# A change to a kernel

A Trainium2 kernel in Tile for eight cores. Each change is traced through the code before it is run; then its result is given, and at the end why.

## The inputs

From the reference program:

~~~python
kernel_name = 'mk_seq_preln_d1_jaxref_r8_a76617'
~~~

The reference program's inputs, by name, type and shape, before any split over the cores:

~~~text
L0_attn_x: bfloat16 [8, 512, 128]
L0_attn_Wq: bfloat16 [128, 128]
L0_attn_bq: bfloat16 [128]
L0_attn_Wk: bfloat16 [128, 128]
L0_attn_bk: bfloat16 [128]
L0_attn_Wv: bfloat16 [128, 128]
L0_attn_bv: bfloat16 [128]
L0_attn_Wo: bfloat16 [128, 128]
L0_attn_bo: bfloat16 [128]
L0_attn_head_mask: bfloat16 [16]
L0_ffn_Wfc_s: bfloat16 [128, 512]
L0_ffn_bfc_s: bfloat16 [512]
L0_ffn_Wproj_s: bfloat16 [512, 128]
L0_ffn_bproj_s: bfloat16 [128]
L0_ffn_Wr: bfloat16 [128, 8]
L0_ffn_Wfc: bfloat16 [8, 128, 512]
L0_ffn_bfc: bfloat16 [8, 512]
L0_ffn_Wproj: bfloat16 [8, 512, 128]
L0_ffn_bproj: bfloat16 [8, 128]
~~~

## The kernel

This version passes the check below.

~~~python
import concourse.bass as bass
import concourse.tile as tile
from concourse import mybir
import numpy as np
import ml_dtypes
from concourse.masks import make_identity
_N_CORES = 8
F32 = mybir.dt.float32
BF16 = mybir.dt.bfloat16
I32 = mybir.dt.int32
U32 = mybir.dt.uint32
ALU = mybir.AluOpType
ACT = mybir.ActivationFunctionType
PSUM = bass.MemoryType.PSUM
H, D, C = 16, 8, 128
T = 512
NT = 4
E = 8
NE = E + 1
HID = 512
EPS = 1e-5
SCALE = 1.0 / (8.0 ** 0.5)
SHIFT = 72.0 / SCALE
Z_LO, Z_HI, Z_FLOOR = 4e-31, 3e36, 1e-34
K_LO = -80.0 / SCALE
(O_INDK, O_INDQ, O_PERM, O_GM, O_BC, O_SEL, O_HS, O_EIO, O_RM) = (
    0, 512, 1024, 1152, 1156, 1164, 1168, 1184, 1192)
N_CONST = 1196
def _constants():
    p = np.arange(128)
    a = np.zeros((128, N_CONST), np.float32)
    h, d = p // 8, p % 8
    g, j = h // 4, h % 4
    r = p % 32
    a[p, O_INDK + 128 * g + 32 * j + 8] = -0.5
    a[p, O_INDQ + 128 * g + 32 * j + 9] = -0.5
    a[p, O_PERM + 32 * j + d] = 1.0
    for k in range(4):
        a[g == k, O_GM + k] = 1.0
        a[p == 32 * k + 8, O_SEL + k] = -1.0
    a[r == 9, O_BC : O_BC + 4] = 1.0
    a[r == 8, O_BC + 4 : O_BC + 8] = 1.0
    a[r == 9, O_BC + 4 : O_BC + 8] = SHIFT
    a[p, O_HS + h] = 1.0
    a[r < 8, O_RM] = 1.0
    a[:, O_EIO : O_EIO + 8] = np.arange(8)
    return a.astype(ml_dtypes.bfloat16)
def input_shard_spec():
    return {"L0_attn_x": (("core_a", "core_b", "hbm"), None, None)}
def kernel(tc, ins, outs):
    nc = tc.nc
    out = outs[0][:, :, :]
    ins = {k: v[tuple(slice(None) for _ in v.shape)] for k, v in ins.items()}
    x = ins["L0_attn_x"]
    Wfc, Wproj = ins["L0_ffn_Wfc"], ins["L0_ffn_Wproj"]
    consts_t = nc.inline_tensor(_constants(), name="consts_t")
    consts = consts_t[:, :]
    with (
        tc.tile_pool(name="const", bufs=1) as cst,
        tc.tile_pool(name="work", bufs=1) as wk,
        tc.tile_pool(name="ptile", bufs=7) as pp,
        tc.tile_pool(name="htile", bufs=6) as hp,
        tc.tile_pool(name="small", bufs=2) as sm,
        tc.tile_pool(name="ps", bufs=1, space=PSUM) as psP,
    ):
        last = [None]
        def mm(*args, **kw):
            last[0] = nc.tensor.matmul(*args, **kw)
        def transpose(*args):
            last[0] = nc.tensor.transpose(*args)
        def behind(fn, *args):
            with tc.issue_after(last[0].ins):
                fn(*args)
        count = [0]
        def ps(shape, dt, bank):
            count[0] += 1
            return psP.tile(shape, dt, name=f"ps{count[0]}", offset=2048 * bank)
        zero = cst.tile([128, T], BF16, name="zero")
        nc.vector.memset(zero[:], 0.0)
        mhalf = cst.tile([128, NT], F32, name="mhalf")
        nc.vector.memset(mhalf[:], -0.5)
        kz = cst.tile([128, H, T], BF16, name="kz")
        nc.vector.memset(kz[:, 0:4, :], 0.0)
        identt = cst.tile([128, 128], BF16, name="ident")
        make_identity(nc, identt[:])
        ident = identt[:]
        x_sb = cst.tile([128, NT, C], BF16, name="x_sb")
        nc.sync.dma_start(out=x_sb[:], in_=x[0].rearrange("(p n) c -> p n c", n=NT))
        wnat = cst.tile([128, 4, C], BF16, name="wnat")
        nc.scalar.dma_start(out=wnat[:, 1, :], in_=ins["L0_attn_Wk"][:, :])
        nc.sync.dma_start(out=wnat[:, 0, :], in_=ins["L0_attn_Wq"][:, :])
        cb = cst.tile([128, N_CONST], BF16, name="cb")
        bqk = cst.tile([128, 2], BF16, name="bqk")
        nc.scalar.dma_start(out=bqk[:, 0:1], in_=ins["L0_attn_bk"].rearrange("(p o) -> p o", o=1))
        nc.sync.dma_start(out=bqk[:, 1:2], in_=ins["L0_attn_bq"].rearrange("(p o) -> p o", o=1))
        nc.scalar.dma_start(out=cb[:], in_=consts)
        nc.sync.dma_start(out=wnat[:, 2, :], in_=ins["L0_attn_Wv"][:, :])
        bv_b = cst.tile([128, C], BF16, name="bv_b")
        nc.sync.dma_start(out=bv_b[:], in_=ins["L0_attn_bv"].partition_broadcast(128))
        nc.sync.dma_start(out=wnat[:, 3, :], in_=ins["L0_attn_Wo"][:, :])
        bo_b = cst.tile([128, C], BF16, name="bo_b")
        nc.sync.dma_start(out=bo_b[:], in_=ins["L0_attn_bo"].partition_broadcast(128))
        hm = cst.tile([128, H], BF16, name="hm")
        nc.sync.dma_start(out=hm[:], in_=ins["L0_attn_head_mask"].partition_broadcast(128))
        wfc = cst.tile([128, NE, HID], BF16, name="wfc")
        w0b = cst.tile([128, NE, HID], BF16, name="w0b")
        wpj = cst.tile([128, NE, 4, C], BF16, name="wpj")
        wr = cst.tile([128, E], BF16, name="wr")
        wr0 = cst.tile([128, E], BF16, name="wr0")
        bpj = cst.tile([128, C], BF16, name="bpj")
        nc.gpsimd.memset(bpj[:], 0.0)
        nc.sync.dma_start(out=wr[:], in_=ins["L0_ffn_Wr"][:, :])
        nc.sync.dma_start(out=wr0[:], in_=ins["L0_ffn_Wr"][0, :].partition_broadcast(128))
        nc.sync.dma_start(out=bpj[0:E, :], in_=ins["L0_ffn_bproj"][:, :])
        nc.sync.dma_start(out=bpj[E:NE, :], in_=ins["L0_ffn_bproj_s"].rearrange("(o c) -> o c", o=1))
        nc.sync.dma_start(out=wfc[:, 0, :], in_=ins["L0_ffn_Wfc_s"][:, :])
        nc.sync.dma_start(out=wfc[:, 1:NE, :], in_=Wfc.rearrange("e c h -> c e h"))
        nc.sync.dma_start(out=w0b[:, 0, :], in_=ins["L0_ffn_Wfc_s"][0, :].partition_broadcast(128))
        nc.sync.dma_start(out=w0b[:, 1:NE, :], in_=Wfc[:, 0, :].partition_broadcast(128))
        nc.sync.dma_start(
            out=wpj[:, 0, :, :], in_=ins["L0_ffn_Wproj_s"].rearrange("(p j) c -> p j c", j=4)
        )
        nc.sync.dma_start(
            out=wpj[:, 1:NE, :, :], in_=Wproj.rearrange("e (p j) c -> p e j c", j=4)
        )
        wpad = cst.tile([128, 2, H, 32], BF16, name="wpad")
        nc.gpsimd.memset(wpad[:, 1], 0.0)
        nc.gpsimd.memset(wpad[:, 0], 0.0)
        ones = cst.tile([128, 128], BF16, name="ones")
        nc.gpsimd.memset(ones[:], 1.0)
        warm = ps([128, T], F32, 3)
        for i in range(6):
            nc.tensor.matmul(warm[:], lhsT=zero[:, 0:128], rhs=zero[:], start=True, stop=True)
        xh = wk.tile([128, NT, C], BF16, name="xh")
        xT = wk.tile([128, T], BF16, name="xT")
        wT = cst.tile([128, 4, C], BF16, name="wT")
        bqkf = cst.tile([128, 2], F32, name="bqkf")
        bmask = cst.tile([128, 2, 4], BF16, name="bmask")
        bias0 = wk.tile([128, 2, 4], F32, name="bias0")
        def ln_stats(src, n, tagn):
            st = sm.tile([128, n, 6], F32, name="st" + tagn)
            mv = sm.tile([128, n, 2], F32, name="mv" + tagn)
            for i in range(n):
                nc.vector.bn_stats(st[:, i, :], src[:, i, :])
            for i in range(n):
                nc.vector.bn_aggr(mv[:, i, :], st[:, i, :])
            rstd = sm.tile([128, n], F32, name="rstd" + tagn)
            nc.gpsimd.tensor_scalar(rstd[:], mv[:, :, 1], EPS, None, ALU.add)
            pw_inst = nc.gpsimd.tensor_tensor(rstd[:], rstd[:], mhalf[:, 0:n], ALU.pow)
            return mv, rstd, pw_inst
        def ln_apply(dst, src, n, stats):
            mv, rstd, _ = stats
            for i in range(n):
                nc.vector.tensor_scalar(
                    dst[:, i, :], src[:, i, :], mv[:, i, 0:1], rstd[:, i : i + 1], ALU.subtract, ALU.mult
                )
        def wtrans(idx, bank):
            pw = ps([128, len(idx), C], BF16, bank)
            for k, i in enumerate(idx):
                nc.tensor.transpose(pw[:, k, :], wnat[:, i, :], ident)
            return pw
        def xtrans(hf):
            px = ps([128, 2, C], BF16, 4 + hf)
            for k in range(2):
                nc.tensor.transpose(px[:, k, :], xh[:, 2 * hf + k, :], ident)
            nc.vector.tensor_copy(xT[:, 256 * hf : 256 * hf + 256], px[:].rearrange("p n c -> p (n c)"))
        lna = ln_stats(x_sb[:, 0:2, :], 2, "a")
        with tc.issue_after(lna[2].ins):
            lnb = ln_stats(x_sb[:, 2:4, :], 2, "b")
        pow_b = lnb[2]
        ln_apply(xh[:, 0:2, :], x_sb[:, 0:2, :], 2, lna)
        pw = wtrans((1, 0), 7)
        warm2 = ps([128, T], F32, 3)
        for i in range(10):
            nc.tensor.matmul(warm2[:, 0:256], lhsT=zero[:, 0:128], rhs=zero[:, 0:256], start=True, stop=True)
        nc.scalar.activation(wT[:, 0:2, :], pw[:], ACT.Copy)
        with tc.issue_after(pow_b.ins):
            nc.gpsimd.tensor_copy(bqkf[:], bqk[:])
        nc.scalar.activation(wpad[:, 0:2, :, 0:8], wT[:, 0:2, :].rearrange("c w (h d) -> c w h d", d=D), ACT.Copy)
        xtrans(0)
        ln_apply(xh[:, 2:4, :], x_sb[:, 2:4, :], 2, lnb)
        for i in range(2):
            bm_inst = nc.gpsimd.tensor_scalar(
                bmask[:, i, :], cb[:, O_GM : O_GM + 4], bqkf[:, i : i + 1], None, ALU.mult
            )
        def biases():
            pb0 = ps([128, 8], F32, 6)
            nc.tensor.matmul(
                pb0[:], lhsT=cb[:, O_PERM : O_PERM + 128], rhs=bmask[:].rearrange("p a b -> p (a b)"),
                start=True, stop=True,
            )
            nc.vector.tensor_tensor(
                bias0[:].rearrange("p a b -> p (a b)"), pb0[:], cb[:, O_BC : O_BC + 8], ALU.add
            )
        qT = wk.tile([128, 4, T], BF16, name="qT")
        kT = wk.tile([128, 4, T], BF16, name="kT")
        sq = [wk.tile([128, 2, 256], BF16, name=f"sq{hf}") for hf in range(2)]
        def padded(dst, w, g, cols, first):
            lw = wpad[:, w, 4 * g : 4 * g + 4, :].rearrange("c h d -> c (h d)")
            mm(dst, lhsT=lw, rhs=xT[:, cols], start=first, stop=False, skip_group_check=True)
        def aug(dst, w, g, hf, last):
            o_ = (O_INDK, O_INDQ)[w] + 128 * g
            nc.tensor.matmul(dst, lhsT=cb[:, o_ : o_ + 128], rhs=sq[hf][:, w, :], start=False, stop=last,
                             skip_group_check=True)
        def evac(w, g, cols, src, eng):
            dst = (kT, qT)[w][:, g, cols]
            b = bias0[:, w, g : g + 1]
            if eng is nc.scalar:
                return nc.scalar.activation(dst, src, ACT.Identity, bias=b, scale=1.0)
            return eng.tensor_scalar(dst, src, b, None, ALU.add)
        with tc.issue_after(bm_inst.ins):
            for g in range(1, 4):
                kz_inst = nc.gpsimd.memset(kz[:, 4 * g : 4 * g + 4, :], 0.0)
        def first_half(hf):
            cols = slice(256 * hf, 256 * hf + 256)
            pk = []
            for w in range(2):
                qk = ps([128, 256], F32, 4 * hf + w)
                nc.tensor.matmul(qk[:], lhsT=wT[:, w, :], rhs=xT[:, cols], start=True, stop=True)
                nc.scalar.activation(
                    sq[hf][:, w, :], qk[:], ACT.Square, bias=bqkf[:, w : w + 1], scale=1.0
                )
            for w in range(2):
                pk.append(ps([128, 256], F32, (2, 6)[hf] + w))
                padded(pk[w][:], w, 0, cols, True)
            if hf == 0:
                with tc.issue_after(last[0].ins):
                    biases()
            for w in range(2):
                aug(pk[w][:], w, 0, hf, True)
                ev = evac(w, 0, cols, pk[w][:], nc.scalar if (hf == 0 and w == 1) else nc.vector)
                if w == 0:
                    spread(0, cols, [nc.vector] * 4)
            return ev
        spread_inst = [None]
        def spread(g, cols, engs):
            for j in range(4):
                rows = slice(32 * j, 32 * j + 32)
                spread_inst[0] = engs[j].tensor_copy(kz[rows, 4 * g + j, cols], kT[rows, g, cols])
        xtrans(1)
        ev0 = first_half(0)
        with tc.issue_after(ev0.ins):
            first_half(1)
        full = slice(0, T)
        def qkgroup(g):
            for w in range(2):
                pk = ps([128, T], F32, 6 + w)
                padded(pk[:], w, g, full, True)
                for hf in range(2):
                    aug(pk[:, 256 * hf : 256 * hf + 256], w, g, hf, hf == 1)
                evac(w, g, full, pk[:], nc.vector)
            spread(g, full, [nc.vector] * 4)
        v_aug = cst.tile([128, NT, H, 10], BF16, name="v_aug")
        v_sb = wk.tile([128, NT, C], BF16, name="v_sb")
        kmin = wk.tile([128, 4], F32, name="kmin")
        kms = wk.tile([128, 4, 4], BF16, name="kms")
        wkey = wk.tile([128, 4, NT, 4], F32, name="wkey")
        sel = cb[:, O_SEL : O_SEL + 4]
        def values():
            pw2 = wtrans((2, 3), 6)
            nc.vector.tensor_copy(wT[:, 2:4, :], pw2[:])
            pv = ps([128, NT, C], F32, 7)
            for n in range(NT):
                nc.tensor.matmul(
                    pv[:, n, :], lhsT=xT[:, n * 128 : (n + 1) * 128], rhs=wT[:, 2, :], start=True, stop=True
                )
            nc.vector.tensor_tensor(
                v_sb[:], pv[:], bv_b[:].unsqueeze(1).to_broadcast([128, NT, C]), ALU.add
            )
        def weights(gs):
            n = len(gs)
            pkw = ps([128, n, NT, 4], F32, 7)
            for i, g in enumerate(gs):
                nc.vector.tensor_reduce(kmin[:, g : g + 1], kT[:, g, :], mybir.AxisListType.X, ALU.min)
                nc.vector.tensor_scalar(kms[:, g, :], sel, kmin[:, g : g + 1], -1.0, ALU.mult, ALU.mult)
                nc.tensor.matmul(
                    pkw[:, i], lhsT=ones[:], rhs=kms[:, g, :].unsqueeze(1).to_broadcast([128, NT, 4]),
                    start=(i == 0), stop=False, skip_group_check=True,
                )
                for kt in range(NT):
                    nc.tensor.matmul(
                        pkw[:, i, kt, :], lhsT=kT[:, g, kt * 128 : (kt + 1) * 128], rhs=sel,
                        start=False, stop=(i == n - 1 and kt == NT - 1), skip_group_check=True,
                    )
            g0 = gs[0]
            nc.scalar.activation(wkey[:, g0 : g0 + n], pkw[:], ACT.Exp, scale=SCALE)
            for g in gs:
                nc.vector.tensor_tensor(
                    v_aug[:, :, 4 * g : 4 * g + 4, 0:8],
                    v_sb[:, :, 32 * g : 32 * g + 32].rearrange("p n (h d) -> p n h d", d=D),
                    wkey[:, g].unsqueeze(3).to_broadcast([128, NT, 4, D]),
                    ALU.mult,
                )
                nc.vector.tensor_copy(v_aug[:, :, 4 * g : 4 * g + 4, 8], wkey[:, g])
        def fold():
            with tc.issue_after(kz_inst.ins):
                nc.gpsimd.tensor_tensor(wr[:], wr[:], wr0[:], ALU.subtract)
                for e in range(NE):
                    nc.gpsimd.tensor_tensor(wfc[:, e, :], wfc[:, e, :], w0b[:, e, :], ALU.subtract)
            nc.sync.dma_start(out=wfc[0:1, 0, :], in_=ins["L0_ffn_bfc_s"].rearrange("(o h) -> o h", o=1))
            nc.sync.dma_start(
                out=wfc[0:1, 1:NE, :], in_=ins["L0_ffn_bfc"].rearrange("(o e) h -> o e h", o=1)
            )
        pieces = [(0, (0, 1)), (1, (0,)), (1, (1,))]
        mine = [wk.tile([128, len(q), C], BF16, name=f"mine{i}") for i, (_, q) in enumerate(pieces)]
        every = [wk.tile([128, 8, len(q) * C], BF16, name=f"every{i}") for i, (_, q) in enumerate(pieces)]
        state = [dict() for _ in range(2)]
        slot = [0]
        def sexp(hf, m, jp, kp, tag="p"):
            q0 = hf * 256
            s = ps([128, 4, 256], F32, 2 * (slot[0] % 3))
            slot[0] += 1
            for k2 in range(2):
                for b in range(2):
                    j = 2 * jp + b
                    kt = 2 * kp + k2
                    nc.tensor.matmul(
                        s[:, 2 * b + k2, :],
                        lhsT=kz[:, 4 * m + j, kt * 128 : (kt + 1) * 128],
                        rhs=qT[:, m, q0 : q0 + 256],
                        start=True,
                        stop=True,
                    )
            if tag == "p":
                p = pp.tile([128, 4, 256], BF16, name="p", tag="p")
            else:
                p = wk.tile([128, 4, 256], BF16, name=tag)
            nc.scalar.activation(p[:], s[:], ACT.Exp, scale=SCALE)
            return p
        def pvmul(hf, m, jp, kp, p):
            if "o" not in state[hf]:
                state[hf]["o"] = ps([128, 2, H, 9], F32, 6)
            o = state[hf]["o"]
            for b in range(2):
                h = 4 * m + 2 * jp + b
                for k2 in range(2):
                    for qt in range(2):
                        nc.tensor.matmul(
                            o[:, qt, h, :],
                            lhsT=p[:, 2 * b + k2, qt * 128 : (qt + 1) * 128],
                            rhs=v_aug[:, 2 * kp + k2, h, 0:9],
                            start=m == 0 and jp == 0 and kp == 0 and b == 0 and k2 == 0 and qt == 0,
                            stop=m == 3 and jp == 1 and kp == 1 and b == 1 and k2 == 1 and qt == 1,
                            skip_group_check=True,
                        )
        def attention(hf, m0, m1):
            for m in range(m0, m1):
                for jp in range(2):
                    for kp in range(2):
                        pvmul(hf, m, jp, kp, sexp(hf, m, jp, kp))
        gbf = [cst.tile([128, 2, C], BF16, name=f"gbf{hf}") for hf in range(2)]
        with tc.issue_after(kz_inst.ins):
            for hf in range(2):
                nc.gpsimd.memset(gbf[hf][:], 0.0)
                nc.gpsimd.memset(gbf[hf][:, :, E : E + 1], 1.0)
        sfx = [""]
        okc = wk.tile([128, 3], F32, name="okc")
        kok = wk.tile([128, 4], F32, name="kok")
        one4 = cst.tile([128, 4], F32, name="one4")
        nc.gpsimd.memset(one4[:], 1.0)
        flag = wk.tile([128, 16], BF16, name="flag")
        flags = wk.tile([128, 8, 16], BF16, name="flags")
        def check_rows():
            nc.vector.scalar_tensor_tensor(
                kok[:], kmin[:], K_LO, one4[:], ALU.is_ge, ALU.mult, accum_out=okc[:, 2:3]
            )
            okn = sm.tile([128, 1], F32, name="okn")
            nc.vector.tensor_reduce(okn[:], okc[:], mybir.AxisListType.X, ALU.add)
            bad = sm.tile([128, 1], BF16, name="bad")
            nc.vector.tensor_scalar(bad[:], okn[:], -1.0, float(4 * H + 4), ALU.mult, ALU.add)
            pf = ps([128, 1], F32, 7)
            mm(pf[:], lhsT=ones[:], rhs=bad[:], start=True, stop=True)
            nc.vector.tensor_scalar(flag[:], pf[:].to_broadcast([128, 16]), 1.0, None, ALU.min)
        def chain(hf):
            o = state[hf]["o"]
            zc = sm.tile([128, 2, H], F32, name="zc")
            nc.vector.tensor_scalar(zc[:], o[:, :, :, 8], Z_FLOOR, None, ALU.max)
            rz = sm.tile([128, 2, H], F32, name="rz")
            nc.vector.reciprocal(rz[:], zc[:])
            on = sm.tile([128, 2, H, D], BF16, name="on")
            for qt in range(2):
                nc.vector.tensor_tensor(
                    on[:, qt],
                    o[:, qt, :, 0:8],
                    rz[:, qt, :].unsqueeze(2).to_broadcast([128, H, D]),
                    ALU.mult,
                )
            yield
            zt = sm.tile([128, 2, H], F32, name="zt")
            nc.vector.tensor_scalar(zt[:], zc[:], Z_HI, None, ALU.is_le)
            nc.vector.scalar_tensor_tensor(
                zt[:], zc[:], Z_LO, zt[:], ALU.is_ge, ALU.mult, accum_out=okc[:, hf : hf + 1]
            )
            yield from finish(hf, on)
        def finish(hf, on):
            po = ps([128, 2, C], BF16, 7)
            for qt in range(2):
                transpose(po[:, qt, :], on[:, qt].rearrange("p h d -> p (h d)"), ident)
            oT = sm.tile([128, 2, C], BF16, name="oT")
            nc.vector.tensor_copy(oT[:], po[:])
            yield
            pa = ps([128, 2, C], F32, 7)
            for qt in range(2):
                mm(pa[:, qt, :], lhsT=oT[:, qt, :], rhs=woT[:], start=True, stop=True)
            acc = wk.tile([128, 2, C], F32, name=f"acc{hf}{sfx[0]}")
            nc.vector.tensor_tensor(acc[:], pa[:], xb[:, 2 * hf : 2 * hf + 2, :], ALU.add)
            x2 = sm.tile([128, 2, C], BF16, name="x2")
            nc.vector.memset(x2[:, :, 0:1], 1.0)
            ln_apply(x2[:, :, 1:], acc[:, :, 1:], 2, ln_stats(acc, 2, "c"))
            yield
            p2 = ps([128, 2, C], BF16, 7)
            for qt in range(2):
                transpose(p2[:, qt, :], x2[:, qt, :], ident)
            x2T = wk.tile([128, 256], BF16, name=f"x2T{hf}{sfx[0]}")
            nc.vector.tensor_copy(x2T[:], p2[:].rearrange("p a c -> p (a c)"))
            state[hf].update(acc=acc, x2T=x2T)
            yield
            pl = ps([128, 2, E], F32, 7)
            for qt in range(2):
                mm(
                    pl[:, qt, :], lhsT=x2T[:, qt * 128 : (qt + 1) * 128], rhs=wr[:], start=True, stop=True
                )
            mx = sm.tile([128, 2, 8], F32, name="mx")
            ix = sm.tile([128, 2, 8], U32, name="ix")
            for qt in range(2):
                nc.vector.max(mx[:, qt, :], pl[:, qt, :])
            df = sm.tile([128, 2], F32, name="df")
            nc.vector.tensor_tensor(df[:], mx[:, :, 0], mx[:, :, 1], ALU.subtract)
            th = sm.tile([128, 2], F32, name="th")
            nc.scalar.activation(th[:], df[:], ACT.Tanh, scale=0.5)
            for qt in range(2):
                nc.vector.max_index(ix[:, qt, :], mx[:, qt, :], pl[:, qt, :])
            ixf = sm.tile([128, 2, 2], F32, name="ixf")
            nc.vector.tensor_copy(ixf[:], ix[:, :, 0:2])
            eq = sm.tile([128, 2, 2, E], F32, name="eq")
            nc.vector.tensor_tensor(
                eq[:],
                cb[:, O_EIO : O_EIO + E].unsqueeze(1).unsqueeze(1).to_broadcast([128, 2, 2, E]),
                ixf[:].unsqueeze(3).to_broadcast([128, 2, 2, E]),
                ALU.is_equal,
            )
            w12 = sm.tile([128, 2, 2], F32, name="w12")
            nc.vector.tensor_scalar(w12[:, :, 0], th[:], 0.5, 0.5, ALU.mult, ALU.add)
            nc.vector.tensor_scalar(w12[:, :, 1], th[:], -0.5, 0.5, ALU.mult, ALU.add)
            nc.vector.tensor_tensor(eq[:], eq[:], w12[:].unsqueeze(3).to_broadcast([128, 2, 2, E]), ALU.mult)
            gate = wk.tile([128, 2, E], F32, name=f"gate{hf}{sfx[0]}")
            nc.vector.tensor_tensor(gate[:], eq[:, :, 0, :], eq[:, :, 1, :], ALU.add)
            nc.vector.tensor_copy(gbf[hf][:, :, 0:E], gate[:])
            yield
            pg = ps([128, 2, C], BF16, 7)
            for qt in range(2):
                transpose(pg[:, qt, :], gbf[hf][:, qt, :], ident)
            gT = wk.tile([128, 2, C], BF16, name=f"gT{hf}{sfx[0]}")
            nc.vector.tensor_copy(gT[:], pg[:])
            yield
            pb = ps([128, 2, C], F32, 7)
            for qt in range(2):
                mm(pb[:, qt, :], lhsT=gT[:, qt, :], rhs=bpj[:], start=True, stop=True)
            acc = state[hf]["acc"]
            nc.vector.tensor_tensor(acc[:], pb[:], acc[:], ALU.add)
            state[hf].update(gate=gate)
        fslot = [0]
        def fc(unit):
            pc, e, js = unit
            hf, qts = pieces[pc]
            w = 128 * len(qts)
            x2T = state[hf]["x2T"][:, 128 * qts[0] : 128 * qts[0] + w]
            f = ps([128, len(js), w], F32, fslot[0] % 4)
            fslot[0] += 1
            wv = wfc[:, e, :].rearrange("c (p j) -> c j p", j=4)
            for i, j in enumerate(js):
                mm(f[:, i, :], lhsT=wv[:, j, :], rhs=x2T, start=True, stop=True)
            h = hp.tile([128, len(js), w], BF16, name="h", tag="h")
            nc.scalar.activation(h[:], f[:], ACT.Gelu_apprx_tanh)
            hs[unit] = h
        pslot = [0]
        hs = {}
        def proj(unit):
            pc, e, js = unit
            hf, qts = pieces[pc]
            h = hs[unit]
            acc, gate = state[hf]["acc"], state[hf].get("gate")
            if js[0] == 0:
                hs["pr"] = ps([128, len(qts), C], F32, 4 + pslot[0] % 3)
                pslot[0] += 1
            pr = hs["pr"]
            for k in range(len(qts)):
                for i, j in enumerate(js):
                    mm(
                        pr[:, k, :],
                        lhsT=h[:, i, k * 128 : (k + 1) * 128],
                        rhs=wpj[:, e, j, :],
                        start=(j == 0 and k == 0),
                        stop=(j == 3 and k == len(qts) - 1),
                        skip_group_check=True,
                    )
            if js[-1] != 3:
                return
            for k, qt in enumerate(qts):
                dst = mine[pc][:, k, :] if e == NE - 1 else acc[:, qt, :]
                if e == 0:
                    nc.vector.tensor_tensor(dst, pr[:, k, :], acc[:, qt, :], ALU.add)
                else:
                    nc.vector.scalar_tensor_tensor(
                        dst, pr[:, k, :], gate[:, qt, e - 1 : e], acc[:, qt, :], ALU.mult, ALU.add
                    )
        woT = cst.tile([128, C], BF16, name="woT")
        hmx = cst.tile([128, 1], F32, name="hmx")
        hsel = cst.tile([128, H], F32, name="hsel")
        order = [(jp, kp) for kp in range(2) for jp in range(2)]
        psa = [sexp(0, 0, jp, kp) for jp, kp in order]
        qkgroup(1)
        psb = [sexp(1, 0, jp, kp, tag=f"pb{jp}{kp}") for jp, kp in order]
        values()
        weights((0,))
        qkgroup(2)
        qkgroup(3)
        weights((1, 2, 3))
        for (jp, kp), p in zip(order, psa):
            pvmul(0, 0, jp, kp, p)
        xb = wk.tile([128, NT, C], F32, name="xb")
        with tc.issue_after(kz_inst.ins):
            nc.gpsimd.tensor_tensor(xb[:], x_sb[:], bo_b[:].unsqueeze(1).to_broadcast([128, NT, C]), ALU.add)
        with tc.issue_after(spread_inst[0].ins):
            nc.vector.scalar_tensor_tensor(
                hsel[:], hm[:], 1.0, cb[:, O_HS : O_HS + H], ALU.mult, ALU.mult, accum_out=hmx[:]
            )
        nc.vector.tensor_scalar(woT[:], wT[:, 3, :], hmx[:], None, ALU.mult)
        fold()
        attention(0, 1, 4)
        for _ in chain(0):
            pass
        for (jp, kp), p in zip(order, psb):
            pvmul(1, 0, jp, kp, p)
        attention(1, 1, 4)
        units = [(0, e, js) for e in range(NE) for js in ((0, 1), (2, 3))]
        units += [(pc, e, (0, 1, 2, 3)) for pc in (1, 2) for e in range(NE)]
        step = chain(1)
        next(step)
        fc(units[0])
        for unit in units[1:4]:
            behind(fc, unit)
        for _ in range(2):
            behind(next, step)
        chain_at = (7, 9, 14, 16)
        for i, unit in enumerate(units):
            if i in chain_at:
                behind(next, step, None)
            if i == 11:
                behind(check_rows)
            behind(proj, unit)
            if i + 4 < len(units):
                behind(fc, units[i + 4])
        ov = out.rearrange("r (p n) c -> p r (n c)", n=NT)
        def exchange(cc):
            for i in range(len(pieces)):
                cc.remote_dma_broadcast_einops(
                    every[i][:],
                    mine[i][:].rearrange("p n c -> p (n c)"),
                    remote_sem=cc.sems[i],
                    repeat="R p f -> S p R f",
                )
            for i in range(len(pieces)):
                cc.wait_inc(cc.sems[i], 16, acquire=[every[i][:]])
        def store():
            for i, (hf, qts) in enumerate(pieces):
                n = 2 * hf + qts[0]
                nc.sync.dma_start(out=ov[:, :, C * n : C * (n + len(qts))], in_=every[i][:])
        with tc.collective(
            replica_groups=[list(range(8))],
            shared_outs=[e[:] for e in every] + [flags[:]],
            sems=len(pieces) + 1,
        ) as cc:
            cc.remote_dma_broadcast_einops(
                flags[:], flag[:], remote_sem=cc.sems[len(pieces)], repeat="R p f -> S p R f"
            )
            cc.wait_inc(cc.sems[len(pieces)], 16, acquire=[flags[:]])
            exchange(cc)
        nbad = wk.tile([1, 1], F32, name="nbad")
        nc.vector.tensor_reduce(nbad[:], flags[0:1, :, 0], mybir.AxisListType.X, ALU.add)
        nbadi = wk.tile([1, 1], I32, name="nbadi")
        nc.vector.tensor_copy(nbadi[:], nbad[:])
        store()
        again = nc.values_load(nbadi[0:1, 0:1], min_val=0, max_val=8)
        with tc.If(again > 0):
            sfx[0] = "s"
            kzr = wk.tile([128, T], BF16, name="kzr")
            rmk = wk.tile([128, 1], F32, name="rmk")
            nc.vector.tensor_copy(rmk[:], cb[:, O_RM : O_RM + 1])
            ons = [wk.tile([128, 2, H, D], BF16, name=f"ons{hf}") for hf in range(2)]
            nsl = 0
            for h in range(H):
                nc.vector.tensor_scalar(kzr[:], kz[:, h, :], rmk[:], None, ALU.mult)
                for n in range(NT):
                    b = 2 * (nsl % 2)
                    nsl += 1
                    sc = ps([128, T], F32, b)
                    nc.tensor.matmul(
                        sc[:], lhsT=qT[:, h // 4, n * 128 : (n + 1) * 128], rhs=kzr[:], start=True, stop=True
                    )
                    m = sm.tile([128, 2], F32, name="rowmax")
                    nc.vector.tensor_reduce(m[:, 0:1], sc[:], mybir.AxisListType.X, ALU.max)
                    nc.vector.tensor_scalar(m[:, 1:2], m[:, 0:1], -SCALE, None, ALU.mult)
                    pe = sm.tile([128, T], BF16, name="pexp")
                    zs = sm.tile([128, 2], F32, name="zsum")
                    nc.scalar.activation(
                        pe[:], sc[:], ACT.Exp, bias=m[:, 1:2], scale=SCALE, accum_out=zs[:, 0:1]
                    )
                    pt = ps([128, NT, 128], BF16, b + 1)
                    for k in range(NT):
                        nc.tensor.transpose(pt[:, k, :], pe[:, k * 128 : (k + 1) * 128], ident)
                    pts = sm.tile([128, NT, 128], BF16, name="ptsb")
                    nc.vector.tensor_copy(pts[:], pt[:])
                    ot = ps([128, D], F32, 4 + nsl % 2)
                    for k in range(NT):
                        nc.tensor.matmul(
                            ot[:], lhsT=pts[:, k, :], rhs=v_sb[:, k, D * h : D * h + D],
                            start=(k == 0), stop=(k == NT - 1),
                        )
                    nc.vector.reciprocal(zs[:, 1:2], zs[:, 0:1])
                    nc.vector.tensor_scalar(ons[n // 2][:, n % 2, h, :], ot[:], zs[:, 1:2], None, ALU.mult)
            for hf in range(2):
                for _ in finish(hf, ons[hf]):
                    pass
            for unit in units:
                fc(unit)
                proj(unit)
            with tc.collective(
                replica_groups=[list(range(8))], shared_outs=[e[:] for e in every], sems=len(pieces)
            ) as cc:
                exchange(cc)
            store()
~~~

## The check

Each version is built for the chip and then run in the instruction-level simulator with its race detector on. The run must end, and the outputs must be finite and agree with the reference within bounds. A version can fail by a data race, a semaphore race, a deadlock, NaN or inf, wrong values, a read of memory that it has not written, or a refusal by the build. The simulator fills memory that was never written with NaN and refuses most reads of bytes that still belong to an earlier tile. Tile gives a tile its slot at its first write; tiles of one tag take their slots in the order in which the code first writes them, while other ready work may be reordered; a deadlock over slots is found when the kernel is built.

## Change 1, to the kernel above

~~~diff
--- before.py
+++ after.py
@@ -157,12 +157,12 @@
         def wtrans(idx, bank):
             pw = ps([128, len(idx), C], BF16, bank)
             for k, i in enumerate(idx):
-                nc.tensor.transpose(pw[:, k, :], wnat[:, i, :], ident)
+                transpose(pw[:, k, :], wnat[:, i, :], ident)
             return pw
         def xtrans(hf):
             px = ps([128, 2, C], BF16, 4 + hf)
             for k in range(2):
-                nc.tensor.transpose(px[:, k, :], xh[:, 2 * hf + k, :], ident)
+                transpose(px[:, k, :], xh[:, 2 * hf + k, :], ident)
             nc.vector.tensor_copy(xT[:, 256 * hf : 256 * hf + 256], px[:].rearrange("p n c -> p (n c)"))
         lna = ln_stats(x_sb[:, 0:2, :], 2, "a")
         with tc.issue_after(lna[2].ins):
@@ -185,7 +185,7 @@
             )
         def biases():
             pb0 = ps([128, 8], F32, 6)
-            nc.tensor.matmul(
+            mm(
                 pb0[:], lhsT=cb[:, O_PERM : O_PERM + 128], rhs=bmask[:].rearrange("p a b -> p (a b)"),
                 start=True, stop=True,
             )
@@ -200,7 +200,7 @@
             mm(dst, lhsT=lw, rhs=xT[:, cols], start=first, stop=False, skip_group_check=True)
         def aug(dst, w, g, hf, last):
             o_ = (O_INDK, O_INDQ)[w] + 128 * g
-            nc.tensor.matmul(dst, lhsT=cb[:, o_ : o_ + 128], rhs=sq[hf][:, w, :], start=False, stop=last,
+            mm(dst, lhsT=cb[:, o_ : o_ + 128], rhs=sq[hf][:, w, :], start=False, stop=last,
                              skip_group_check=True)
         def evac(w, g, cols, src, eng):
             dst = (kT, qT)[w][:, g, cols]
@@ -216,7 +216,7 @@
             pk = []
             for w in range(2):
                 qk = ps([128, 256], F32, 4 * hf + w)
-                nc.tensor.matmul(qk[:], lhsT=wT[:, w, :], rhs=xT[:, cols], start=True, stop=True)
+                mm(qk[:], lhsT=wT[:, w, :], rhs=xT[:, cols], start=True, stop=True)
                 nc.scalar.activation(
                     sq[hf][:, w, :], qk[:], ACT.Square, bias=bqkf[:, w : w + 1], scale=1.0
                 )
@@ -242,14 +242,14 @@
         with tc.issue_after(ev0.ins):
             first_half(1)
         full = slice(0, T)
-        def qkgroup(g):
-            for w in range(2):
-                pk = ps([128, T], F32, 6 + w)
-                padded(pk[:], w, g, full, True)
-                for hf in range(2):
-                    aug(pk[:, 256 * hf : 256 * hf + 256], w, g, hf, hf == 1)
-                evac(w, g, full, pk[:], nc.vector)
-            spread(g, full, [nc.vector] * 4)
+        def qkgroup(g, w):
+            pk = ps([128, T], F32, 6 + w)
+            padded(pk[:], w, g, full, True)
+            for hf in range(2):
+                aug(pk[:, 256 * hf : 256 * hf + 256], w, g, hf, hf == 1)
+            evac(w, g, full, pk[:], nc.vector)
+            if w == 0:
+                spread(g, full, [nc.vector] * 4)
         v_aug = cst.tile([128, NT, H, 10], BF16, name="v_aug")
         v_sb = wk.tile([128, NT, C], BF16, name="v_sb")
         kmin = wk.tile([128, 4], F32, name="kmin")
@@ -259,9 +259,10 @@
         def values():
             pw2 = wtrans((2, 3), 6)
             nc.vector.tensor_copy(wT[:, 2:4, :], pw2[:])
+        def values2():
             pv = ps([128, NT, C], F32, 7)
             for n in range(NT):
-                nc.tensor.matmul(
+                mm(
                     pv[:, n, :], lhsT=xT[:, n * 128 : (n + 1) * 128], rhs=wT[:, 2, :], start=True, stop=True
                 )
             nc.vector.tensor_tensor(
@@ -273,12 +274,12 @@
             for i, g in enumerate(gs):
                 nc.vector.tensor_reduce(kmin[:, g : g + 1], kT[:, g, :], mybir.AxisListType.X, ALU.min)
                 nc.vector.tensor_scalar(kms[:, g, :], sel, kmin[:, g : g + 1], -1.0, ALU.mult, ALU.mult)
-                nc.tensor.matmul(
+                mm(
                     pkw[:, i], lhsT=ones[:], rhs=kms[:, g, :].unsqueeze(1).to_broadcast([128, NT, 4]),
                     start=(i == 0), stop=False, skip_group_check=True,
                 )
                 for kt in range(NT):
-                    nc.tensor.matmul(
+                    mm(
                         pkw[:, i, kt, :], lhsT=kT[:, g, kt * 128 : (kt + 1) * 128], rhs=sel,
                         start=False, stop=(i == n - 1 and kt == NT - 1), skip_group_check=True,
                     )
@@ -305,29 +306,33 @@
         mine = [wk.tile([128, len(q), C], BF16, name=f"mine{i}") for i, (_, q) in enumerate(pieces)]
         every = [wk.tile([128, 8, len(q) * C], BF16, name=f"every{i}") for i, (_, q) in enumerate(pieces)]
         state = [dict() for _ in range(2)]
-        slot = [0]
-        def sexp(hf, m, jp, kp, tag="p"):
+        order = [(jp, kp) for kp in range(2) for jp in range(2)]
+        tiles = [(hf, 0, jp, kp) for hf in range(2) for jp, kp in order]
+        tiles += [(hf, m, jp, kp) for hf in range(2) for m in range(1, 4) for jp, kp in order]
+        ptile = {}
+        def sexp(i):
+            hf, m, jp, kp = tiles[i]
             q0 = hf * 256
-            s = ps([128, 4, 256], F32, 2 * (slot[0] % 3))
-            slot[0] += 1
+            s = ps([128, 4, 256], F32, 2 * (i % 3))
             for k2 in range(2):
                 for b in range(2):
-                    j = 2 * jp + b
                     kt = 2 * kp + k2
-                    nc.tensor.matmul(
+                    mm(
                         s[:, 2 * b + k2, :],
-                        lhsT=kz[:, 4 * m + j, kt * 128 : (kt + 1) * 128],
+                        lhsT=kz[:, 4 * m + 2 * jp + b, kt * 128 : (kt + 1) * 128],
                         rhs=qT[:, m, q0 : q0 + 256],
                         start=True,
                         stop=True,
                     )
-            if tag == "p":
+            if 4 <= i < 8:
+                p = wk.tile([128, 4, 256], BF16, name=f"pb{i}")
+            else:
                 p = pp.tile([128, 4, 256], BF16, name="p", tag="p")
-            else:
-                p = wk.tile([128, 4, 256], BF16, name=tag)
             nc.scalar.activation(p[:], s[:], ACT.Exp, scale=SCALE)
-            return p
-        def pvmul(hf, m, jp, kp, p):
+            ptile[i] = p
+        def pvmul(i):
+            hf, m, jp, kp = tiles[i]
+            p = ptile[i]
             if "o" not in state[hf]:
                 state[hf]["o"] = ps([128, 2, H, 9], F32, 6)
             o = state[hf]["o"]
@@ -335,19 +340,14 @@
                 h = 4 * m + 2 * jp + b
                 for k2 in range(2):
                     for qt in range(2):
-                        nc.tensor.matmul(
+                        mm(
                             o[:, qt, h, :],
                             lhsT=p[:, 2 * b + k2, qt * 128 : (qt + 1) * 128],
                             rhs=v_aug[:, 2 * kp + k2, h, 0:9],
-                            start=m == 0 and jp == 0 and kp == 0 and b == 0 and k2 == 0 and qt == 0,
-                            stop=m == 3 and jp == 1 and kp == 1 and b == 1 and k2 == 1 and qt == 1,
+                            start=i in (0, 4) and b == 0 and k2 == 0 and qt == 0,
+                            stop=i in (19, 31) and b == 1 and k2 == 1 and qt == 1,
                             skip_group_check=True,
                         )
-        def attention(hf, m0, m1):
-            for m in range(m0, m1):
-                for jp in range(2):
-                    for kp in range(2):
-                        pvmul(hf, m, jp, kp, sexp(hf, m, jp, kp))
         gbf = [cst.tile([128, 2, C], BF16, name=f"gbf{hf}") for hf in range(2)]
         with tc.issue_after(kz_inst.ins):
             for hf in range(2):
@@ -465,7 +465,7 @@
             hf, qts = pieces[pc]
             w = 128 * len(qts)
             x2T = state[hf]["x2T"][:, 128 * qts[0] : 128 * qts[0] + w]
-            f = ps([128, len(js), w], F32, fslot[0] % 4)
+            f = ps([128, len(js), w], F32, (4, 5, 0, 1)[fslot[0] % 4])
             fslot[0] += 1
             wv = wfc[:, e, :].rearrange("c (p j) -> c j p", j=4)
             for i, j in enumerate(js):
@@ -481,7 +481,7 @@
             h = hs[unit]
             acc, gate = state[hf]["acc"], state[hf].get("gate")
             if js[0] == 0:
-                hs["pr"] = ps([128, len(qts), C], F32, 4 + pslot[0] % 3)
+                hs["pr"] = ps([128, len(qts), C], F32, (2, 3, 6)[pslot[0] % 3])
                 pslot[0] += 1
             pr = hs["pr"]
             for k in range(len(qts)):
@@ -507,45 +507,61 @@
         woT = cst.tile([128, C], BF16, name="woT")
         hmx = cst.tile([128, 1], F32, name="hmx")
         hsel = cst.tile([128, H], F32, name="hsel")
-        order = [(jp, kp) for kp in range(2) for jp in range(2)]
-        psa = [sexp(0, 0, jp, kp) for jp, kp in order]
-        qkgroup(1)
-        psb = [sexp(1, 0, jp, kp, tag=f"pb{jp}{kp}") for jp, kp in order]
-        values()
-        weights((0,))
-        qkgroup(2)
-        qkgroup(3)
-        weights((1, 2, 3))
-        for (jp, kp), p in zip(order, psa):
-            pvmul(0, 0, jp, kp, p)
+        def late():
+            with tc.issue_after(spread_inst[0].ins):
+                nc.vector.scalar_tensor_tensor(
+                    hsel[:], hm[:], 1.0, cb[:, O_HS : O_HS + H], ALU.mult, ALU.mult, accum_out=hmx[:]
+                )
+            nc.vector.tensor_scalar(woT[:], wT[:, 3, :], hmx[:], None, ALU.mult)
         xb = wk.tile([128, NT, C], F32, name="xb")
         with tc.issue_after(kz_inst.ins):
             nc.gpsimd.tensor_tensor(xb[:], x_sb[:], bo_b[:].unsqueeze(1).to_broadcast([128, NT, C]), ALU.add)
-        with tc.issue_after(spread_inst[0].ins):
-            nc.vector.scalar_tensor_tensor(
-                hsel[:], hm[:], 1.0, cb[:, O_HS : O_HS + H], ALU.mult, ALU.mult, accum_out=hmx[:]
-            )
-        nc.vector.tensor_scalar(woT[:], wT[:, 3, :], hmx[:], None, ALU.mult)
         fold()
-        attention(0, 1, 4)
-        for _ in chain(0):
-            pass
-        for (jp, kp), p in zip(order, psb):
-            pvmul(1, 0, jp, kp, p)
-        attention(1, 1, 4)
         units = [(0, e, js) for e in range(NE) for js in ((0, 1), (2, 3))]
         units += [(pc, e, (0, 1, 2, 3)) for pc in (1, 2) for e in range(NE)]
-        step = chain(1)
-        next(step)
-        fc(units[0])
-        for unit in units[1:4]:
-            behind(fc, unit)
+        half = [chain(0), chain(1)]
+        def seg(hf):
+            next(half[hf], None)
+        after = {i: [(pvmul, i)] for i in range(8, 20)}
+        after[0] = [(qkgroup, 1, 0)]
+        after[1] = [(qkgroup, 1, 1)]
+        after[2] = [(values,), (values2,)]
+        after[3] = [(weights, (0,))]
+        after[4] = [(qkgroup, 2, 0)]
+        after[5] = [(qkgroup, 2, 1), (pvmul, 0)]
+        after[6] = [(weights, (1,)), (pvmul, 1), (pvmul, 2)]
+        after[7] = [(qkgroup, 3, 0), (pvmul, 3)]
+        after[8].append((qkgroup, 3, 1))
+        after[11].append((weights, (2,)))
+        after[13].append((weights, (3,)))
+        after[14].append((late,))
+        after[19].append((seg, 0))
+        after[20] = [(seg, 0)]
+        after[21] = [(seg, 0), (pvmul, 4), (pvmul, 5)]
+        after[22] = [(pvmul, 6), (pvmul, 7)]
+        after[23] = [(pvmul, 20), (pvmul, 21)]
+        after[24] = [(pvmul, 22), (pvmul, 23)]
+        after[25] = [(seg, 0), (pvmul, 24)]
+        after[26] = [(seg, 0), (pvmul, 25), (pvmul, 26)]
+        after[27] = [(pvmul, 27)]
+        after[28] = [(pvmul, 28)]
+        after[29] = [(seg, 0), (pvmul, 29), (fc, units[0]), (fc, units[1])]
+        after[30] = [(seg, 0), (pvmul, 30), (fc, units[2]), (fc, units[3])]
+        after[31] = [(pvmul, 31), (seg, 1)]
+        sexp(0)
+        behind(sexp, 1)
+        behind(sexp, 2)
+        for i in range(32):
+            if i + 3 < 32:
+                behind(sexp, i + 3)
+            for fn, *args in after[i]:
+                behind(fn, *args)
         for _ in range(2):
-            behind(next, step)
+            behind(seg, 1)
         chain_at = (7, 9, 14, 16)
         for i, unit in enumerate(units):
             if i in chain_at:
-                behind(next, step, None)
+                behind(seg, 1)
             if i == 11:
                 behind(check_rows)
             behind(proj, unit)
~~~

### Trace

1. Hunks in the diff's order.
- `wtrans`, `xtrans`, `biases`, `aug`, `first_half`: PE calls now go through `mm`/`transpose`, so `last[0]` follows every PE instruction.
- `qkgroup(g, w)`: split per `w`; bank 6 for w=0, bank 7 for w=1; spread after w=0.
- `values`/`values2`: split; bank 6, then bank 7.
- `weights`: through `mm`; bank 7; now called one group at a time.
- `sexp(i)`/`pvmul(i)`: indexed by `tiles`; scores in banks 2*(i%3) and the next; tag "p" for i outside 4..7; `o` in bank 6.
- `fc` banks (4,5,0,1); `proj` banks (2,3,6).
- Main part: the table `after` interleaves everything through `behind`; `late`, `fold` and `xb` are moved.

2. `last[0]` and `behind`. `with tc.issue_after(last[0].ins): fn(*args)` adds, to each instruction the callee traces on that instruction's engine, an edge to the last PE instruction. Since `mm` and `transpose` now record every one, each callee's PE work follows the previous callee's last PE instruction. In `first_half`, `biases()` under `issue_after(last[0].ins)` evaluates its argument before `last` changes, so no instruction depends on itself. `late` traces no PE instruction and gets no edge from `behind`. The table therefore fixes the PE order between callees.

3. Tile list. `tiles` has 0..3 = (0, m=0), 4..7 = (1, m=0), 8..19 = hf 0 with m=1..3, 20..31 = hf 1 with m=1..3. The accumulation start is `i in (0, 4)` and the stop is `i in (19, 31)`. hf 0 runs 0,1,2,3,8..19; hf 1 runs 4..7,20..31. Each begins at its start tile, so `has_written` of the bank is cleared once per group.

4. Do the seven "p" slots suffice? In trip 5 `sexp(8)` is traced with 0..3 still unread: 5 tiles. In trip 22 `sexp(25)` has 20..25 live: 6. In trip 23 `sexp(26)` precedes `pvmul(20)`: 20..26, exactly 7. In trip 24 `sexp(27)` has 22..27: 6. The count never reaches 8, so `bufs=7` closes it.

5. Are kz, qT and v_aug written before use? `sexp(8)` in trip 5 needs group 1, from trips 0 and 1. `sexp(12)` in trip 9 needs group 2, from trips 4 and 5. `sexp(16)` in trip 13 needs group 3, from trips 7 and 8. `pvmul(0)` in trip 5 needs `weights((0,))` of trip 3; `pvmul(8)` needs `weights((1,))` of trip 6; `pvmul(12)` needs trip 11; `pvmul(16)` needs trip 13. The source order is right, provided each producer can obtain its PSUM bank.

6. Bank 6, trip by trip. Trip 0: `pk = ps([128, T], F32, 6 + w)` for group 1, bytes 0..2047, read by the vector `evac`, then dead. Trip 2: `pw2`, read by one copy. Trip 4: group 2, w=0, evacuated. Trip 5: `pvmul(0)` runs `state[hf]["o"] = ps([128, 2, H, 9], F32, 6)`: 2*16*9*4 = 1152 bytes at the same start. This tile is accumulated by tiles 0,1,2,3,8..19 and read in the first segment of `chain(0)`, reached through `after[19].append((seg, 0))`. It is live from trip 5 to trip 19.

7. Does another tile take bank 6 between trips 5 and 19? `after[7] = [(qkgroup, 3, 0), (pvmul, 3)]`. `qkgroup(3, 0)` calls `ps([128, T], F32, 6)`: offset 12288, 2048 bytes, overlapping all 1152 bytes of `o`. Its first write is the `padded` matmul. Tile gives it the bytes only after the release of their present owner, and `o`'s release depends on all of its accessors, down to `pvmul(19)` and the `nc.vector.tensor_tensor(on[:, qt], o[:, qt, :, 0:8], ...)` reads.

8. Could those accessors run without group 3? `pvmul(16)` needs `ptile[16]`, made by `sexp(16)` from `kz[:, 12 + ...]` and `qT[:, 3, ...]`. The kz blocks come from `spread(3, ...)` inside `qkgroup(3, 0)`, after its `evac` of the very tile that waits for bank 6. `pvmul(3)` also stands behind `qkgroup(3, 0)` in the PE chain. So `qkgroup(3, 0)` waits for `o`'s release, the release waits for `pvmul(16)`, and that waits for `qkgroup(3, 0)`.

9. Could the scheduler give bank 6 to group 3's tile first, avoiding the cycle? The edges of step 2 run `pvmul(0)` → `sexp(9)` → `weights((1,))` → `pvmul(1)`, `pvmul(2)` → `sexp(10)` → `qkgroup(3, 0)`, all on PE. `o` must be written first on every legal order. In the earlier version the groups 1 to 3 were all traced before the first `pvmul`, so their bank 6 tiles were dead by then. The cycle stands on every schedule.

10. Remaining places. Bank 7: `qkgroup(1, 1)`, `values2`, the `weights`, `qkgroup(2, 1)`, `qkgroup(3, 1)` and the chain tiles are each read out before the next. `o` of hf 1 starts in trip 21, after the first segment of `chain(0)` in trip 19. The chain has seven segments; hf 0 gets trips 19, 20, 21, 25, 26, 29, 30, and hf 1 gets 1+2+4 calls. `fc` of units 0..3 uses banks 4,5,0,1, whose scores 29 and 30 are already exponentiated. `proj` starts in bank 2 after score 31, and bank 6 follows the `o` reads. `woT` is written in trip 14 and first read in trip 21.

11. Weighing: the only fault found is the bank 6 cycle in trip 7, and it is certain because the PE edges fix the order. It arises over the allocation of a tile, before any instruction is simulated, so neither wrong sums nor a stale read can come first. The forecast is a deadlock over the PSUM slot, found when the kernel is built.

Verdict before the run: it deadlocks (chance of passing: 4 in 100).

### Result

The version deadlocked.

~~~text
concourse.bass_interp.DeadlockException: Deadlock detected!
Tile ps35_473 (needed by I-474, InstMatmult from kernel.py::68) is waiting for a slot of tag 'offset=12288 bytes=2048 bufs=1 align_bytes=32' of pool 'ps' (bufs=1); all of that tag's slots are held by ps31_423.
If the tiles on a line above must be live at the same time, raise bufs= for their tag or give some of them another tag.
If tiles on the same bytes must be live at the same time, give one of them other bytes, for example with offset= or a larger ring window.
Core 0, ins I-475, InstMatmult from kernel.py::68 deadlocked waiting for instruction I-474, InstMatmult from kernel.py::68 to start in instruction I-475
Core 0, ins I-476, InstMatmult from kernel.py::68 deadlocked waiting for instruction I-475, InstMatmult from kernel.py::68 to start in instruction I-476
Core 0, ins I-477, InstTensorScalarPtr from kernel.py::210 deadlocked waiting for instruction I-475, InstMatmult from kernel.py::68 to complete in instruction I-477
Core 0, ins I-477, InstTensorScalarPtr from kernel.py::210 deadlocked waiting for instruction I-474, InstMatmult from kernel.py::68 to complete in instruction I-477
Core 0, ins I-478, InstTensorCopy from kernel.py::239 deadlocked waiting for instruction I-477, InstTensorScalarPtr from kernel.py::210 to complete in instruction I-478
Core 0, ins I-479, InstTensorCopy from kernel.py::239 deadlocked waiting for instruction I-477, InstTensorScalarPtr from kernel.py::210 to complete in instruction I-479
Core 0, ins I-481, InstTensorCopy from kernel.py::239 deadlocked waiting for instruction 
~~~

## Trying a fix

Steps 7 to 9 found this fault. By count, ps35_473 is `qkgroup(3, 0)`'s `pk`, needed by I-474; ps31_423 is `o`; offset=12288 is bank 6. The message is cut. Group 3's w=0 tile needs a bank free by trip 7: bank 7, read out after `weights((1,))`.

~~~diff
--- before.py
+++ after.py
@@ -244,5 +244,5 @@
         full = slice(0, T)
         def qkgroup(g, w):
-            pk = ps([128, T], F32, 6 + w)
+            pk = ps([128, T], F32, 7 if g == 3 else 6 + w)
             padded(pk[:], w, g, full, True)
             for hf in range(2):
~~~

Bank 6 then belongs to `o` alone from trip 5 to trip 19. In bank 7 the trip 7 tile waits only for the exponential of `weights((1,))`, and the trip 8 tile for the trip 7 `evac`; neither waits for `pvmul(16)`. Both fill 2048 bytes, exactly one bank. The seven "p" slots peak at exactly seven tiles, and each producer stands ahead of its readers. The remaining risk is a later fault that the build deadlock hid. Chance of passing: 91 in 100.

The patched version passed the check.

The run confirms that no deadlock remains and that the checked outputs agree; the patched version was not run on a chip. The patch cures the fault and keeps the interleaving. It gives up the alternation of banks inside group 3: the matmuls of `qkgroup(3, 1)` now wait for the `evac` of `qkgroup(3, 0)` in bank 7. By the same reading, tracing `qkgroup(3, 0)` before `(pvmul, 0)` is another place to mend.

## Why change 1 failed

The deciding rule is Tile's, and the message states it: a tile waits for the bytes that it was given until the tile holding them is released. Tile also keeps the first writes of overlapping tiles in program order, so group 3's tile could not pass `o`. Before the change all the group tiles and all the `weights` were traced before the first `pvmul`, which kept bank 6 free of any producer that `o` still needed.

On a chip. The build stops while the instructions are being ordered, so no program exists and nothing reaches a chip.

The trace in hindsight. The forecast of the deadlock was right. Steps 7 and 8 decided it, and step 9 closed the escape by another order. One false claim, harmless here, stands in two steps: step 1, "so `last[0]` follows every PE instruction", and step 2, "`mm` and `transpose` now record every one". The `warm` and `warm2` loops and the `sc`, `pt` and `ot` calls under `tc.If` still use `nc.tensor` directly; all lie outside the `after` table. Recounted and correct: 1152 bytes for `o`, the peak of 7 "p" tiles in trip 23, and seven chain segments. The failing build ended before simulation; the patched version then passed with the change's `fc` and `proj` banks and its seven "p" slots.

To carry over. When a change starts a long PSUM accumulation earlier, list every later tile on the same bank until the accumulator's last read. Check whether any of them produces an input that the accumulation still needs, or is ordered ahead of one of its remaining matmuls or reads by an added edge, as `qkgroup(3, 0)` is ahead of `pvmul(3)`.
